# A change to a kernel

A Trainium2 kernel in raw Bass. Each change is traced through the code before it is run; then its result is given, and at the end why.

## The inputs

From the reference program:

~~~python
kernel_name = 'mk_gnn_ffn_d1_gnn_r8_6b59af'
~~~

The reference program's inputs, by name, type and shape:

~~~text
x: float32 [1250, 512]
src: int32 [20000]
dst: int32 [20000]
L0_gnn_Wq: float32 [512, 2048]
L0_gnn_bq: float32 [2048]
L0_gnn_Wk: float32 [512, 2048]
L0_gnn_bk: float32 [2048]
L0_gnn_Wv: float32 [512, 2048]
L0_gnn_bv: float32 [2048]
L0_gnn_Wskip: float32 [512, 2048]
L0_gnn_bskip: float32 [2048]
L0_gnn_Wlin: float32 [2048, 512]
L0_gnn_blin: float32 [512]
L0_gnn_gamma: float32 [512]
L0_gnn_beta: float32 [512]
L0_ffn_and_w1: float32 [160, 160]
L0_ffn_and_b1: float32 [160]
L0_ffn_and_w2: float32 [160, 160]
L0_ffn_and_b2: float32 [160]
L0_ffn_or_w1: float32 [160, 160]
L0_ffn_or_b1: float32 [160]
L0_ffn_or_w2: float32 [160, 160]
L0_ffn_or_b2: float32 [160]
L0_ffn_xor_w1: float32 [160, 160]
L0_ffn_xor_b1: float32 [160]
L0_ffn_xor_w2: float32 [160, 160]
L0_ffn_xor_b2: float32 [160]
~~~

## The kernel

This version passes the check below. Parts that the changes do not touch are left out, as marked.

~~~python
from contextlib import ExitStack
import numpy as np
import concourse.bass as bass
from concourse import mybir
F32 = mybir.dt.float32
F32R = mybir.dt.float32r
BF16 = mybir.dt.bfloat16
F16 = mybir.dt.float16
I32 = mybir.dt.int32
U16 = mybir.dt.uint16
U8 = mybir.dt.uint8
ALU = mybir.AluOpType
ACT = mybir.ActivationFunctionType
AX_X = mybir.AxisListType.X
N = 1250
E = 20000
D = 512
H = 4
P = 128
R = 128
NT = -(-N // R)
ER = 125
ET = E // ER
KC = D // P
# ... lines 25 to 28 left out
NS = -(-N // P)
# ... lines 30 to 33 left out
LAST_ROWS = N - (NS - 1) * P
SPARE = 2 * ER
RESULTS = 3
RING = 13
MARGIN = 2
SCALE = 1.0 / float(np.sqrt(D))
MASKED = 1.0e30
# ... lines 41 to 46 stand in the diff
FEAT_ROWS = 3 * OPS * ROW_FEAT
Z_LOW = 80
ROUND = 12582912.0
LO_HI_OUT = 80
G_PROD, M_PROD, K_PROD = range(3)
LAST_G = 3 * (H - 1)
# ... lines 53 to 89 left out
def graph_layer(nc, x, src, dst, weights, bias_cols, blin, gamma, beta, mlp_w1, mlp_w2, mlp_b2, out):
    mats = nc.dram_tensor("products", [2 * H, P, 2, KC, D], F32).ap()
    regrouped = nc.dram_tensor("regrouped", [2, P, Q, NS * QR], F32).ap()
    with ExitStack() as ctx:
        at = [(nc.sbuf_base + 511) // 512 * 512]
        sizes = {F32: 4, F32R: 4, I32: 4, BF16: 2, F16: 2, U16: 2}
        def put(name, shape, dt):
            t = nc.alloc_sbuf_tensor_at(name, shape, dt, offset=at[0])
            at[0] += (int(np.prod(shape[1:])) * sizes[dt] + 31) // 32 * 32
            return t
        def sem(name):
            return ctx.enter_context(nc.semaphore(name))
        xT_at = at[0]
        xT = [put(f"xT_{s}", [P, KC, XW], F32R) for s in ("hi", "lo")]
        first_at = at[0]
        count = put("count", [P, NT, PLANES * NP], U16)
        aside_at = first_at + (NT - X_ASIDE) * PLANES * NP * 2
        acc_at = at[0]
        acc = put("acc", [P, NT, D], F32)
# ... lines 109 to 125 left out
        nib_id = put("nib_id", [P, 16], F32)
# ... lines 127 to 136 left out
        at[0] = (at[0] + 511) // 512 * 512
        arena = at[0]
        opnd = [[put(f"opnd{i}_{s}", [P, KC, D], F32R) for s in ("hi", "lo")] for i in range(4)]
        stage = [put(f"stage{i}", [P, KC, D], F32) for i in range(2)]
        prod_parts = put("prod_parts", [P, 2, KC, D], F32R)
        prod = [prod_parts[:, s] for s in range(2)]
        ring_at = at[0]
# ... lines 144 to 148 left out
        edge_p_at = at[0]
# ... lines 150 to 166 left out
        rows = stage[0][0:4, 2, :]
        cd_rows = stage[1][0:2 * H].rearrange("p k n -> p (k n)")[:, 0:XW]
        assert at[0] <= nc.sbuf_usable_end, at[0] - nc.sbuf_usable_end
        at[0] = ring_at
        srow_bc = put("srow_bc", [P, D], F32)
        assert at[0] <= ring_at + 2 * RING * NP, at[0] - ring_at
        at[0] = edge_p_at
        vrow_bc = put("vrow_bc", [P, D], F32)
        assert at[0] <= edge_p_at + 2 * 4 * ET + 4 * NP, at[0] - edge_p_at
        at[0] = xT_at
        early = [put(f"early{i}", [P, KC, D], F32) for i in range(2)]
        assert at[0] <= first_at, at[0] - first_at
        at[0] = (aside_at + 31) // 32 * 32
        x_aside = put("x_aside", [P, X_ASIDE, D], F32)
        assert at[0] <= acc_at, at[0] - acc_at
        at[0] = first_at
        feat3 = put("feat3", [P, 3, OPS, ROW_FEAT], F32R)
        featT = put("featT", [FEAT_ROWS, R], F32R)
# ... lines 185 to 190 stand in the diff
        mbuf = put("mbuf", [P, 2, KC, D], F32R)
        gbuf = put("gbuf", [P, 2, KC, D], F32R)
        tT = put("tT", [P, 2, KC, T_SLOTS, P], F32R)
        pT = put("pT", [P, 2, NS, P], F32R)
        y = put("y", [P, 2, NS, D], F32R)
        maskb = put("maskb", [P, N], BF16)
        prob = [put(f"prob{i}", [P, XW], F32) for i in range(2)]
        whole = put("whole", [P, Q, NS, QR], F32)
        assert at[0] <= nc.sbuf_usable_end, at[0] - nc.sbuf_usable_end
        at[0] = arena
        gamma_bc = put("gamma_bc", [P, D], F32)
        beta_bc = put("beta_bc", [P, D], F32)
        w2_bc = put("w2_bc", [P, OPS * HID], F32)
        w1_parts = put("w1_parts", [FEAT_ROWS, 2, OPS * HID], F32R)
        b2_bc = put("b2_bc", [P, OPS], F32)
        xres = [put(f"xres{i}", [P, D], F32) for i in range(2)]
        centred = put("centred", [P, D], F32)
        tail_end = at[0]
        at[0] = tail_end - 2 * 4 * D
        w1_raw = put("w1_raw", [FEAT_ROWS, 2, OPS * HID], F32)
# ... lines 211 to 216 stand in the diff
        ps_r = ctx.enter_context(nc.psum_tensor("ps_r", [P, 2, BANK], F32))
        wbank = [ps_t[:, 0, :], ps_t[:, 1, :], ps_o[:, :], ps_r[:, 0, :]]
        ps_brow = ps_r[0:4, 1, :]
        ps_uv = ps_s[0:2 * H, BANK:3 * BANK].rearrange("p (a n) -> p a n", a=2)
        ps_uvT = [ps_s[:, BANK * (1 + a):BANK * (1 + a) + KC * 2 * H] for a in range(2)]
        ps_bcast = [ps_s[0:R, 2 * BANK:3 * BANK], ps_r[0:R, 1, :]]
        ps_cd = ps_s[0:R, 0:NT * 2 * H].rearrange("p (t s h) -> p t h s", s=2, h=H)
        ps_cc = ps_s[0:R, NT * 2 * H:NT * 2 * H + H]
        ps_total = ps_s[0:1, BANK:BANK + NT * SUMS]
        s_bits, s_top, s_nib = small[0:R, 0:64], small[0:R, 64:68], small[0:R, 68:72]
        s_w = [small[0:R, 72 + OPS * i:72 + OPS * i + OPS] for i in range(2)]
        s_gate = [small[0:R, 78 + i:79 + i] for i in range(2)]
        s_b2 = [small[0:R, 80 + i:81 + i] for i in range(2)]
        s_act, s_flag, s_part = small[0:R, 82:83], small[0:R, 83:86], small[0:R, 86:89]
# ... lines 231 to 237 stand in the diff
        early_in = [sem(f"early_in{i}") for i in range(2)]
        prod_out = [sem(f"prod_out{i}") for i in range(KC)]
        dve_step, pool_step, tail_step = sem("dve_step"), sem("pool_step"), sem("tail_step")
        ids_ready, consts_ready = sem("ids_ready"), sem("consts_ready")
        hi_ready = [sem(f"hi_ready{i}") for i in range(2)]
        split_ready = [sem(f"split_ready{i}") for i in range(2)]
# ... lines 244 to 261 left out
        rot_done, rot_hi, rot_free = sem("rot_done"), sem("rot_hi"), sem("rot_free")
# ... lines 263 to 267 left out
        stored, whole_in = sem("stored"), sem("whole_in")
        out_ps, acc_ready = sem("out_ps"), sem("acc_ready")
        h_mean, h_square, h_rstd = sem("h_mean"), sem("h_square"), sem("h_rstd")
        xb_ready, res_ready = sem("xb_ready"), sem("res_ready")
        z_mean, z_square, z_rstd, z_scale = sem("z_mean"), sem("z_square"), sem("z_rstd"), sem("z_scale")
        rows_marked, w1_ready = sem("rows_marked"), sem("w1_ready")
# ... lines 274 to 280 stand in the diff
        def feat_bank(t):
# ... lines 282 to 287 stand in the diff
            return early[n - 2] if n in (2, 3) else stage[n % 2]
        def last_use(n):
            h, m = divmod(n, 5)
            return 3 * h + (0, 0, 1, 2, 2)[m]
        t_jobs = {2: [(1, 0), (1, 1)], 3: [(1, 2), (1, 3)], 5: [(2, 0)], 7: [(2, 1)]}
        next_jobs = {NT: [(0, 0), (0, 1)], NT + 1: [(0, 2), (0, 3)]}
# ... lines 294 to 303 left out
        LAST_T = fill["t", t_jobs[7][-1]]
# ... lines 305 to 322 left out
        def rot(h, local):
            return 4 + 20 * h + local
        @block.sync
        def _(sp):
            for k in range(KC):
                for n in range(2):
                    sp.dma_start(stage[n][:, k, :], weights[n][0][:, k, :]).then_inc(first_in[n][k], 16)
            sp.dma_start(bcol[:], bias_cols).then_inc(bias_in, 16)
            for n in (3, 2):
                sp.dma_start(early[n - 2][:], weights[n][0]).then_inc(early_in[n - 2], 16)
            for i, ends in enumerate((src, dst)):
                for a, w in EDGE_ROWS:
                    sp.dma_start(edge_i[a:a + w, i, :], ends[a:a + w, :]).then_inc(edges_in, 16)
            full = R * (NT - 1)
            x_tiles = x[0:full, :].rearrange("(t p) n -> p t n", p=R)
            sp.dma_start(x_aside[:], x_tiles[:, 0:X_ASIDE, :]).then_inc(x_in, 16)
            sp.dma_start(acc[:, X_ASIDE:NT - 1, :], x_tiles[:, X_ASIDE:NT - 1, :]).then_inc(x_in, 16)
            sp.wait_ge(pads_ready, 1)
            sp.dma_start(acc[0:LAST_ROWS, NT - 1, :], x[full:N, :]).then_inc(x_in, 16)
            for n in range(4, 5 * H):
                if n < 6:
                    sp.wait_ge(first_lo, 2 * KC)
                else:
                    sp.wait_ge(split_ready[n % 2], n // 2 - 1)
                sp.dma_start(stage[n % 2][:], weights[n % 5][n // 5]).then_inc(stage_in[n % 2], 16)
            sp.wait_ge(onehot_used, uses_before(NT, 0))
            sp.dma_start(srow_bc[0:R, :], blin.partition_broadcast(R)).then_inc(blin_in, 16)
            sp.wait_ge(prod_done, 12 * H)
            for i in range(KC):
                sp.wait_ge(prod_out[i], 32 * H)
            sp.dma_start(gbuf[:].bitcast(F32), mats[0]).then_inc(g_in, 16)
            sp.dma_start(mbuf[:].bitcast(F32), mats[1]).then_inc(m_in, 16)
            def regroup(h, d):
                n = NT * h + d
                sp.wait_ge(turned, n + 1)
                to = regrouped[d % 2].rearrange("(r a) q c -> q a r c", r=Q)
                for q in range(Q):
                    part = prob[1][QR * q:QR * q + QR, :].rearrange("p (r c) -> p r c", r=Q)
                    sp.dma_start(to[q], part).then_inc(stored, 16)
                sp.wait_ge(stored, 16 * Q * (n + 1))
                sp.wait_ge(pt_free, 2 * n + 1)
                sp.dma_start(whole[:].rearrange("p q k b -> p (q k b)"),
                             regrouped[d % 2].rearrange("p q c -> p (q c)")).then_inc(whole_in, 16)
            with sp.Fori(0, H - 1) as h:
                for d in range(NT):
                    regroup(h, d)
                    if d == 1:
                        sp.wait_ge(rot_done, rot(h, LAST_Y + 1))
                        sp.dma_start(mbuf[:].bitcast(F32), mats[bass.ds(2 * h + 3, 1)][0]).then_inc(m_in, 16)
                    if d == 7:
                        sp.wait_ge(rot_done, rot(h, LAST_T + 1))
                        sp.dma_start(gbuf[:].bitcast(F32), mats[bass.ds(2 * h + 2, 1)][0]).then_inc(g_in, 16)
            for d in range(2):
                regroup(H - 1, d)
            sp.wait_ge(rot_done, rot(H - 1, LAST_Y + 1))
            sp.dma_start(gamma_bc[0:R, :], gamma.partition_broadcast(R)).then_inc(tail_in, 16)
            sp.dma_start(beta_bc[0:R, :], beta.partition_broadcast(R)).then_inc(tail_in, 16)
            sp.dma_start(w2_bc[0:R, :], mlp_w2.partition_broadcast(R)).then_inc(tail_in, 16)
            sp.dma_start(b2_bc[0:R, :], mlp_b2.partition_broadcast(R)).then_inc(tail_in, 16)
# ... lines 382 to 391 stand in the diff
                if d >= 4:
                    store(d - 4)
                if d < NT - 1:
                    regroup(H - 1, d)
# ... lines 396 to 403 stand in the diff
        @block.gpsimd
        def _(pool):
            nc.gpsimd.iota(node_id[0:ER, :], [[1, XW]], base=0, channel_multiplier=0,
                           allow_small_or_imprecise_dtypes=True).then_inc(ids_ready, 1)
            nc.gpsimd.memset(ones[:], 1.0).then_inc(pool_step, 1)
            nc.gpsimd.memset(ident[:], 0.0).then_inc(pool_step, 1)
# ... lines 410 to 418 left out
            nc.gpsimd.iota(nib_id[0:R, :], [[1, 16]], base=int(ROUND), channel_multiplier=0,
# ... lines 420 to 429 left out
            def link(ins):
                steps[0] += 1
                ins.then_inc(pool_step, 1)
                pool.wait_ge(pool_step, steps[0])
            def factors(t, ready):
                link(nc.gpsimd.tensor_scalar(veps[0:R, t], mv[0:R, t, 1], EPS, None, ALU.add))
                link(nc.gpsimd.tensor_tensor(rstd[0:R, t], veps[0:R, t], eps_pow[0:R, t], ALU.pow))
                link(nc.gpsimd.tensor_tensor(nmr[0:R, t], mv[0:R, t, 0], rstd[0:R, t], ALU.mult))
                nc.gpsimd.tensor_scalar(nmr[0:R, t], nmr[0:R, t], -1.0, None, ALU.mult).then_inc(ready, 1)
# ... lines 439 to 446 left out
            link(nc.gpsimd.memset(row_mask[:, 0:1], 1.0))
            for base, way in ((-OPS * ROW_FEAT, 1), (2 * OPS * ROW_FEAT - 1, -1)):
                link(nc.gpsimd.affine_select(out=row_mask[:, 0:1], in_=row_mask[:, 0:1], compare_op=ALU.is_ge,
                                             fill=0.0, base=base, pattern=[[0, 1]], channel_multiplier=way))
            nc.gpsimd.tensor_scalar(row_mask[:, 1:2], row_mask[:, 0:1], -1.0, 1.0, ALU.mult,
                                    ALU.add).then_inc(rows_marked, 1)
            def inverse_spread(t, square, ready):
                link(nc.gpsimd.tensor_scalar(veps[0:R, t:t + 1], stats[0:R, t, square:square + 1], 1.0 / D, EPS,
                                             ALU.mult, ALU.add))
                nc.gpsimd.tensor_tensor(rstd[0:R, t:t + 1], veps[0:R, t:t + 1], eps_pow[0:R, t:t + 1],
                                        ALU.pow).then_inc(ready, 1)
            def h_factor(t):
                pool.wait_ge(h_square, t + 1)
                inverse_spread(t, 1, h_rstd)
            def z_factors(t):
# ... lines 462 to 464 left out
                nc.gpsimd.tensor_scalar(stats[0:R, t, 4:5], rstd[0:R, t:t + 1], 1.0, None, ALU.add)
                nc.gpsimd.tensor_scalar(nmr[0:R, t:t + 1], mv[0:R, t, 1:2], rstd[0:R, t:t + 1], -1.0,
                                        ALU.mult, ALU.mult).then_inc(z_scale, 1)
            def choice(t):
                z, w = z_low[t % 2], s_w[t % 2]
                pool.wait_ge(z_low_ready, t + 1)
                link(nc.gpsimd.tensor_scalar(s_flag, z[0:R, 1:4], 0.5, None, ALU.is_gt))
                nc.gpsimd.tensor_copy(w[:, 0:1], s_flag[:, 0:1])
                link(nc.gpsimd.tensor_scalar(s_act, s_flag[:, 0:1], -1.0, 1.0, ALU.mult, ALU.add))
                link(nc.gpsimd.tensor_tensor(w[:, 1:2], s_act, s_flag[:, 1:2], ALU.mult))
                nc.gpsimd.tensor_tensor(w[:, 2:3], s_act, w[:, 1:2], ALU.subtract).then_inc(choice_ready, 1)
# ... lines 476 to 492 stand in the diff
                if d >= 3:
                    choice(d - 3)
                    gates(d - 3)
# ... lines 496 to 515 stand in the diff
                for n in operands(p):
                    if n % 2 == odd:
                        if n == 3:
                            act.wait_ge(diag_ready, 1)
                        elif n == 2:
                            act.wait_ge(early_in[odd], 16)
                        else:
# ... lines 523 to 542 left out
            def save_product_hi(p, i):
                h, kind = divmod(p, 3)
                if kind == K_PROD:
                    if h == 0:
                        act.wait_ge(prod_done, 4 * p + i + 1)
                        act.wait_ge(prod_free, 4 * p + i)
                        nc.scalar.activation(acc[:, i, :], wbank[bank_of("P", p, i)], ACT.Copy).then_inc(prod_free, 1)
                    if h == H - 1:
                        act.wait_ge(prod_free, 4 * p + i + 1)
                        act.wait_ge(prod_out[i], 32 * H)
                        nc.scalar.activation(prod[0][:, i, :], acc[:, i, :], ACT.Copy).then_inc(prod_hi, 1)
# ... lines 554 to 595 left out
            def rotating_hi(h, local, kind, a):
                r = rot(h, local)
                act.wait_ge(rot_done, r + 1)
# ... lines 599 to 628 left out
            def h_squares(t):
                act.wait_ge(acc_ready, NT * H + t + 1)
                nc.scalar.activation(mv[0:R, t, 0:1], stats[0:R, t, 0:1], ACT.Copy, scale=1.0 / D).then_inc(h_mean, 1)
                act.wait_ge(h_mean, t + 1)
                nc.scalar.activation(junk[0:R, :], acc[0:R, t, :], ACT.Square, scale=-1.0, bias=mv[0:R, t, 0:1],
                                     accum_out=stats[0:R, t, 1:2]).then_inc(h_square, 1)
            def z_squares(t):
                act.wait_ge(res_ready, t + 1)
                nc.scalar.activation(mv[0:R, t, 1:2], stats[0:R, t, 2:3], ACT.Copy, scale=1.0 / D).then_inc(z_mean, 1)
                act.wait_ge(z_mean, t + 1)
                nc.scalar.activation(junk[0:R, :], acc[0:R, t, :], ACT.Square, scale=-1.0, bias=mv[0:R, t, 1:2],
                                     accum_out=stats[0:R, t, 3:4]).then_inc(z_square, 1)
            def scale_rows(t):
                act.wait_ge(z_scale, t + 1)
                act.wait_ge(z_low_ready, t + 1)
                nc.scalar.activation(acc[0:R, t, :], acc[0:R, t, :], ACT.Identity, scale=stats[0:R, t, 4:5],
                                     bias=nmr[0:R, t:t + 1]).then_inc(o_scaled, 1)
# ... lines 646 to 673 left out
            def last_head(h):
                for t in range(NT - 2):
                    rotating_hi(h, t, "y", t)
                for d in range(NT):
# ... lines 678 to 692 left out
                    if d >= 2:
                        h_squares(d - 2)
                        z_squares(d - 2)
                last_high(h, 0)
                last_high(h, 1)
                scale_rows(NT - 3)
# ... lines 699 to 708 stand in the diff
                head(h)
            last_head(H - 1)
        @block.vector
        def _(dve):
            steps = [0]
            def link(ins):
                steps[0] += 1
                ins.then_inc(dve_step, 1)
                dve.wait_ge(dve_step, steps[0])
            def split_lo(p, odd):
                for n in operands(p):
                    if n % 2 == odd:
                        dve.wait_ge(hi_ready[odd], n // 2)
                        nc.vector.tensor_tensor(opnd[n % 4][1][:], raw(n)[:], opnd[n % 4][0][:].bitcast(F32),
                                                ALU.subtract).then_inc(split_ready[odd], 1)
            def onehots(some):
                for t in some:
# ... lines 726 to 729 left out
                    nc.vector.tensor_scalar(onehot_src[i][0:ER, 0:NP], node_id[0:ER, 0:NP],
                                            edge_p[0:ER, 0, t:t + 1], edge_p[0:ER, 1, t:t + 1],
                                            ALU.is_equal, ALU.mult)
                    a, w = R * windows_of(t)[0], R * len(windows_of(t))
                    nc.vector.tensor_scalar(onehot_dst[i][0:ER, 0:w], node_id[0:ER, a:a + w],
                                            edge_f[0:ER, 1, t:t + 1], None,
                                            ALU.is_equal).then_inc(onehot_ready, 1)
# ... lines 737 to 743 left out
            def skip_lo(i):
                dve.wait_ge(prod_hi, 8 * H + i + 1)
                nc.vector.tensor_tensor(prod[1][:, i, :], acc[:, i, :], prod[0][:, i, :].bitcast(F32),
                                        ALU.subtract).then_inc(ksplit_ready, 1)
            def save_product(p, some):
                h, kind = divmod(p, 3)
                for i in some:
# ... lines 751 to 753 left out
                    if kind == K_PROD:
                        a = acc[:, i, :]
                        nc.vector.tensor_tensor(a, wbank[bank_of("P", p, i)], a, ALU.add).then_inc(prod_free, 1)
                        continue
                    dve.wait_ge(prod_hi, 4 * (2 * h + kind) + i + 1)
                    ins = nc.vector.tensor_tensor(prod[1][:, i, :], wbank[bank_of("P", p, i)], prod[0][:, i, :].bitcast(F32),
                                                  ALU.subtract)
                    ins.then_inc(prod_free, 1)
            def edge_places():
                dve.wait_ge(edges_in, 32 * len(EDGE_ROWS))
                dve.wait_ge(ids_ready, 1)
                link(nc.vector.tensor_copy(edge_f[0:ER], edge_i[0:ER]))
                source, place = edge_f[0:ER, 0, :], at_plane[0:ER, :]
                link(nc.vector.tensor_scalar(place, source, -float(NP // 2), 1.0 / NP, ALU.add, ALU.mult))
                link(nc.vector.tensor_scalar(place, place, ROUND, None, ALU.add))
                link(nc.vector.tensor_scalar(place, place, ROUND, None, ALU.subtract))
                nc.vector.scalar_tensor_tensor(out=edge_p[0:ER, 0, :], in0=place, scalar=-float(NP), in1=source,
                                               op0=ALU.mult, op1=ALU.add)
                link(nc.vector.tensor_scalar(weight_i[0:ER, :], place, 4 * 2.0 ** 23, ONE_BITS, ALU.mult, ALU.add))
# ... lines 773 to 782 left out
            def turned_lo(t):
                dve.wait_ge(xt_hi, t + 1)
                nc.vector.tensor_tensor(xT[1][:, :, R * t:R * t + R],
                                        wbank[bank_of("T", t)].rearrange("p (k r) -> p k r", k=KC),
                                        xT[0][:, :, R * t:R * t + R].bitcast(F32),
                                        ALU.subtract).then_inc(xt_free, 1)
# ... lines 789 to 792 left out
            nc.vector.memset(acc[LAST_ROWS // 32 * 32:P, NT - 1, :], 0.0).then_inc(pads_ready, 1)
            for k in range(KC):
                for n in range(2):
                    dve.wait_ge(first_hi, 2 * k + n + 1)
                    nc.vector.tensor_tensor(opnd[n][1][:, k, :], stage[n][:, k, :], opnd[n][0][:, k, :].bitcast(F32),
                                            ALU.subtract).then_inc(first_lo, 1)
            dve.wait_ge(early_in[1], 16)
            dve.wait_ge(consts_ready, 1)
            for k in range(KC):
                diagonal = early[1][:, k, P * k:P * k + P]
                ins = nc.vector.tensor_tensor(diagonal, diagonal, ident[:], ALU.add)
# ... lines 804 to 806 left out
            for b in range(4):
# ... lines 808 to 814 left out
                link(nc.vector.tensor_copy(hi, both))
                link(nc.vector.tensor_tensor(lo, both, hi.bitcast(F32), ALU.subtract))
            link(nc.vector.tensor_tensor(bprod[:], bcol[:, 0, :], bcol[:, 1, :], ALU.mult))
            nc.vector.tensor_reduce(bsum[:], bprod[:].rearrange("p (h k) -> p h k", h=H), AX_X,
                                    ALU.add).then_inc(bias_parts, 1)
            split_lo(1, 1)
            for job in JOBS:
# ... lines 822 to 829 left out
                if p == LAST_G + 2 and i == 0:
                    dve.wait_ge(uvT_done, 1)
                    link(nc.vector.tensor_reduce(g0[:].rearrange("p h k -> p k h"), ps_uvT[1].rearrange(
                        "p (k h s) -> p k h s", k=KC, s=2), AX_X, ALU.add))
                    link(nc.vector.tensor_reduce(u_full[:], ps_uvT[0].rearrange("p (k h s) -> p k h s", k=KC, s=2),
                                                 AX_X, ALU.add))
                    link(nc.vector.tensor_copy(u_parts[:, :, 0, :], u_full[:]))
                    nc.vector.tensor_tensor(u_parts[:, :, 1, :], u_full[:], u_parts[:, :, 0, :].bitcast(F32),
                                            ALU.subtract).then_inc(g0_ready, 1)
# ... lines 839 to 854 left out
                if p == 3 * H - 1:
                    if i == 1:
                        dve.wait_ge(brow_done, 1)
                        nc.vector.tensor_copy(rows, ps_brow).then_inc(brow_saved, 1)
# ... lines 859 to 869 left out
            link(nc.vector.tensor_reduce(cd[0:R], ps_cd, AX_X, ALU.add))
            nc.vector.tensor_tensor(cd[0:R], cd[0:R], cconst[0:R, :].unsqueeze(1).broadcast_to([R, NT, H]),
                                    ALU.add).then_inc(cd_ready, 1)
            dve.wait_ge(total_done, 1)
            link(nc.vector.tensor_reduce(bytesum[:], ps_total.rearrange("p (t b) -> p b t", b=SUMS), AX_X,
                                         ALU.add))
            nc.vector.tensor_scalar(bytesum[:, SUMS - 1:], bytesum[:, SUMS - 1:], 1.0e6, None,
                                    ALU.mult).then_inc(pt_free, 1)
            dve.wait_ge(pt_free, 1)
            link(nc.vector.tensor_reduce(total[:], bytesum[:], AX_X, ALU.add))
            link(nc.vector.tensor_scalar(total[:], total[:], float(E), None, ALU.not_equal))
# ... lines 881 to 884 left out
            nc.vector.tensor_tensor(srow_bc[0:R, :], ps_bcast[1], srow_bc[0:R, :],
                                    ALU.add).then_inc(bcast_saved, 1)
            link(nc.vector.tensor_reduce(rowsum[0:R, :], planesum[0:R, :, 0:SUMS - 1], AX_X, ALU.add))
            dve.wait_ge(total_ready, 1)
            missed = dve.value_load(total_i[0:1, 0:1], min_val=0, max_val=1)
            with dve.If(missed > 0):
                for d in range(NT):
                    def rows_again(t):
                        nc.vector.tensor_scalar(again_src[0:ER, :], node_id[0:ER, 0:N],
                                                edge_f[0:ER, 0, bass.ds(t, 1)], None, ALU.is_equal)
                        nc.vector.tensor_scalar(onehot_dst[0][0:ER, 0:R], node_id[0:ER, R * d:R * d + R],
                                                edge_f[0:ER, 1, bass.ds(t, 1)], None,
                                                ALU.is_equal).then_inc(again_ready, 1)
# ... lines 898 to 902 left out
                    nc.vector.tensor_reduce(rowsum[0:R, d:d + 1], ps_s[0:R, 0:N], AX_X, ALU.add)
# ... lines 904 to 908 left out
            for t in range(NT):
                dve.wait_ge(skip_done, t + 1)
                bank = ps_o[0:R, :] if t % 2 == 0 else ps_r[0:R, 0, :]
                nc.vector.scalar_tensor_tensor(out=acc[0:R, t, :], in0=vrow_bc[0:R, :], scalar=has[0:R, t:t + 1],
                                               in1=bank, op0=ALU.mult, op1=ALU.add).then_inc(skip_free, 1)
                dve.wait_ge(skip_free, t + 1)
                nc.vector.tensor_tensor(acc[0:R, t, :], acc[0:R, t, :], srow_bc[0:R, :],
                                        ALU.add).then_inc(acc_ready, 1)
            def rotating_lo(h, local, kind, a):
                dve.wait_ge(rot_hi, rot(h, local) + 1)
                if kind == "y":
                    nc.vector.tensor_tensor(y[:, 1, a, :], ps_r[:, local % 2, :],
                                            y[:, 0, a, :].bitcast(F32), ALU.subtract).then_inc(rot_free, 1)
# ... lines 922 to 924 left out
                for j, c in enumerate(parts):
                    ins = nc.vector.scalar_tensor_tensor(
                        out=t_slice(1, c, g), in0=t_bank(local, g, j),
                        scalar=g0_col(head, c), in1=t_slice(0, c, g).bitcast(F32),
                        op0=ALU.add, op1=ALU.subtract)
                ins.then_inc(rot_free, 1)
            def peaks(h, d):
# ... lines 932 to 937 left out
                nc.vector.tensor_tensor_reduce(at_prob, ps_s[0:R, 0:N], maskb[0:R, :], 1.0, -0.1 * MASKED,
                                               ALU.subtract, ALU.max, top[0:R, d:d + 1]).then_inc(top_ready, 1)
                dve.wait_ge(top_ready, n + 2)
                nc.vector.tensor_tensor(shift[0:R, d:d + 1], top[0:R, d:d + 1], cd_col(h, d),
                                        ALU.add).then_inc(shift_ready, 1)
                dve.wait_ge(shift_ready, n + 1)
                nc.vector.tensor_scalar(nbias[0:R, d:d + 1], cd_col(h, d), shift[0:R, d:d + 1],
                                        SCALE, ALU.subtract, ALU.mult).then_inc(nbias_ready, 1)
            def weigh(h, d):
                n = NT * h + d
                dve.wait_ge(exp_done, n + 1)
                nc.vector.tensor_tensor_reduce(at_prob, at_prob, count[0:R, d, 0:N], 1.0, 0.0, ALU.mult, ALU.add,
# ... lines 950 to 961 left out
            def half_low(h, d, g):
                a, b = HALVES[g]
                dve.wait_ge(pt_hi, 2 * (NT * h + d) + g + 1)
                nc.vector.tensor_tensor(pT[:, 1, a:b, :].rearrange("p k (q b) -> p k q b", q=Q),
                                        whole[:, :, a:b, :].rearrange("p q k b -> p k q b"),
                                        pT[:, 0, a:b, :].rearrange("p k (q b) -> p k q b", q=Q).bitcast(F32),
                                        ALU.subtract).then_inc(pt_free, 1)
# ... lines 969 to 971 left out
            def last_low(h, g):
                a, b = HALVES[g]
                dve.wait_ge(pt_hi, 2 * (NT * h + NT - 1) + g + 1)
                nc.vector.tensor_tensor(pT[:, 1, a:b, :].rearrange("p k r -> p (k r)"), ps_s[:, P * a:P * b],
                                        pT[:, 0, a:b, :].rearrange("p k r -> p (k r)").bitcast(F32),
                                        ALU.subtract).then_inc(pt_free, 1)
            def add_out(h, d, last):
# ... lines 979 to 982 left out
                nc.vector.scalar_tensor_tensor(out=acc[0:R, d, :], in0=out_bank(d, last)[0:R, :], scalar=zinv[0:R, d:d + 1],
                                               in1=acc[0:R, d, :], op0=ALU.mult, op1=ALU.add,
# ... lines 985 to 990 left out
            def split_w1():
# ... lines 992 to 996 left out
                chain(nc.vector.tensor_tensor(w1_raw[:], w1_raw[:], w1_parts[:].bitcast(F32), ALU.subtract))
                chain(nc.vector.tensor_scalar(w1_parts[:], w1_parts[:].bitcast(F32), row_mask[:, 1:2], None,
                                              ALU.mult))
                nc.vector.scalar_tensor_tensor(out=w1_parts[:], in0=w1_raw[:], scalar=row_mask[:, 0:1],
                                               in1=w1_parts[:].bitcast(F32), op0=ALU.mult,
                                               op1=ALU.add).then_inc(w1_ready, 1)
            def centre(t):
                dve.wait_ge(h_mean, t + 1)
                if t:
                    dve.wait_ge(res_ready, t)
                chain(nc.vector.scalar_tensor_tensor(out=centred[0:R, :], in0=acc[0:R, t, :], scalar=mv[0:R, t, 0:1],
                                                     in1=gamma_bc[0:R, :], op0=ALU.subtract, op1=ALU.mult))
            def residual(t):
# ... lines 1010 to 1016 stand in the diff
                dve.wait_ge(z_rstd, t + 1)
                nc.vector.tensor_scalar(z[0:R, :], acc[0:R, t, 0:Z_LOW], mv[0:R, t, 1:2], rstd[0:R, t:t + 1],
                                        ALU.subtract, ALU.mult).then_inc(z_low_ready, 1)
                dve.wait_ge(z_low_ready, t + 1)
                flags = z[0:R, 1:4].unsqueeze(1)
                chain(nc.vector.scalar_tensor_tensor(out=s_bits, in0=z[0:R, 16:80], scalar=0.5,
                                                     in1=bits_w[0:R, :], op0=ALU.is_gt, op1=ALU.mult))
                nc.vector.tensor_copy(feats[0:R, 0:2, 4:10].rearrange("p s (r f) -> p s r f", r=2),
                                      flags.unsqueeze(1).broadcast_to([R, 2, 2, 3]))
                chain(nc.vector.tensor_reduce(s_top, s_bits.rearrange("p (g j) -> p g j", g=4), AX_X, ALU.max))
                chain(nc.vector.tensor_scalar(s_nib, s_top, -1.0, 16.0, ALU.mult, ALU.add))
                nc.vector.tensor_tensor(feats[0:R, 2, 4:10].rearrange("p (r f) -> p r f", r=2),
                                        flags.broadcast_to([R, 2, 3]),
                                        feats[0:R, 0, 4:10].rearrange("p (r f) -> p r f", r=2).bitcast(F32),
                                        ALU.subtract)
                chain(nc.vector.scalar_tensor_tensor(out=feats[0:R, 0:2, 0:4],
# ... lines 1033 to 1038 stand in the diff
                nc.vector.tensor_tensor(feat3[0:R],
# ... lines 1040 to 1045 stand in the diff
                    nc.vector.scalar_tensor_tensor(out=ps_hid[r], in0=ps_hid[r], scalar=0.0, in1=w2_bc[0:R, :],
                                                   op0=ALU.max, op1=ALU.mult,
                                                   accum_out=s_sel[t % 2][:, r:r + 1]).then_inc(hid_free, 1)
            def results(t):
                sel_ = s_sel[t % 2]
                dve.wait_ge(hid_free, 2 * (t + 1))
                dve.wait_ge(gate_ready, t + 1)
                chain(nc.vector.tensor_scalar(sel_, sel_, s_b2[t % 2], 0.0, ALU.add, ALU.max))
                chain(nc.vector.tensor_scalar(sel_, sel_, 15.0, ROUND, ALU.min, ALU.add))
                for r in range(2):
                    ins = nc.vector.tensor_scalar(hot[:, 16 * r:16 * r + 16], nib_id[0:R, :],
                                                  sel_[:, r:r + 1], s_gate[t % 2], ALU.is_equal, ALU.mult)
                chain(ins)
# ... lines 1059 to 1065 stand in the diff
            def head(h):
                for t in range(NT - 2):
                    rotating_lo(h, t, "y", t)
                for d in range(NT + 2):
                    if d < NT:
                        peaks(h, d)
# ... lines 1072 to 1078 left out
                        add_out(h, d - 2, False)
                    if 0 <= d - 1 < NT:
                        whole_low(h, d - 1)
            def last_head(h):
                for t in range(NT - 2):
                    rotating_lo(h, t, "y", t)
# ... lines 1085 to 1091 stand in the diff
                        rotating_lo(h, local, "t", (g, half, h))
                    if d < 2:
                        rotating_lo(h, fill["y", NT - 2 + d], "y", NT - 2 + d)
                    if d >= 2:
                        add_out(h, d - 2, True)
                    if d >= 1:
                        whole_low(h, d - 1)
                    if d == 2:
                        split_w1()
                        dve.wait_ge(w1_ready, 1)
                    if d >= 2:
                        centre(d - 2)
                        residual(d - 2)
                    if d >= 3:
# ... lines 1106 to 1112 stand in the diff
                half_low(h, NT - 2, 1)
                centre(NT - 3)
                dots(NT - 4)
# ... lines 1116 to 1135 stand in the diff
                head(h)
            last_head(H - 1)
        @block.tensor
        def _(pe):
            def mm3(out_, a, b, start, stop):
                nc.tensor.matmul(out_, a[0], b[0], start=start, stop=False)
# ... lines 1142 to 1186 left out
            def uv_parts(h, wq, wk):
                if h == 0:
                    pe.wait_ge(bias_parts, 1)
                for a, (w, b) in enumerate(((wq, 1), (wk, 0))):
                    for k in range(KC):
                        at = 2 * H * (KC * h + k)
                        for s in range(2):
                            ins = nc.tensor.matmul(ps_uv[:, a, :], bpad[:, b, at:at + 2 * H], w[s][:, k, :],
# ... lines 1195 to 1253 left out
            nc.tensor.matmul(ps_bcast[0], sel[:, 0, :], rows, start=True, stop=True)
            nc.tensor.matmul(ps_bcast[1], sel[:, 1, :], rows, start=True, stop=True).then_inc(bcast_done, 1)
# ... lines 1256 to 1286 left out
            def score_side(h, local, g, part_, first=False):
                r = rot(h, local)
# ... lines 1289 to 1297 left out
                ins.then_inc(rot_done, 1)
            def values(h, local, t):
                pe.wait_ge(rot_free, rot(h, local) - 1)
# ... lines 1301 to 1303 left out
                ins.then_inc(rot_done, 1)
            def scores(h, d, cols):
                n = NT * h + d
                if cols[0] == 0:
                    pe.wait_ge(top_ready, n + 1)
                    if d == 0:
                        pe.wait_ge(rot_free, rot(h, 0))
                    if d in (4, 8):
                        pe.wait_ge(rot_free, rot(h, fill["t", t_jobs[d - 1][-1]] + 1))
# ... lines 1313 to 1325 left out
            def hidden(t):
                pe.wait_ge(w1_ready, 1)
                pe.wait_ge(featT_ready, t + 1)
                for r in range(2):
                    if t:
                        pe.wait_ge(hid_free, 2 * t + r - 1)
# ... lines 1332 to 1340 left out
            def outputs(h, d, last=False, turns={}, hids={}):
# ... lines 1342 to 1345 left out
                if d == 0:
                    pe.wait_ge(rot_free, rot(h, LAST_Y + 1))
# ... lines 1348 to 1358 left out
            pe.wait_ge(g_in, 16)
# ... lines 1360 to 1366 left out
            def head(h):
                pe.wait_ge(m_in, 16 * (h + 1))
                for t in range(NT - 2):
                    values(h, t, t)
                for d in range(NT + 2):
                    if d < NT:
                        scores(h, d, [0, 1, 2])
                    for local, g, part_ in side_fills(False, d):
                        if g == 0:
                            pe.wait_ge(g_in, 16 * (h + 2))
# ... lines 1377 to 1381 left out
            def last_head(h):
                pe.wait_ge(m_in, 16 * (h + 1))
# ... lines 1384 to 1407 left out
def kernel(**inputs):
# ... lines 1409 to 1412 left out
    def rows_first(w):
        return np.ascontiguousarray(w.reshape(H, KC, P, D).transpose(0, 2, 1, 3))
# ... lines 1415 to 1444 left out
    out = nc.dram_tensor("out_0", (N, D), F32, kind="ExternalOutput").ap()
# ... lines 1446 to 1448 left out
    return r.results[0]["out_0"]
~~~

## The check

Each version is built for the chip and then run in the instruction-level simulator with its race detector on. The run must end, and the outputs must be finite and agree with the reference within bounds. A version can fail by a data race, a semaphore race, a deadlock, NaN or inf, wrong values, a read of memory that it has not written, or a refusal by the build. The simulator fills memory that was never written with NaN and refuses most reads of bytes that still belong to an earlier tile.

## Change 1, to the kernel above

~~~diff
--- before.py
+++ after.py
@@ -41,6 +41,7 @@
 EPS = 1e-5
 BANK = 512
 HID = 160
+BY_POOL = NT - 2
 FEAT = 6
 OPS = 3
 ROW_FEAT = 2 * FEAT
@@ -185,6 +186,7 @@
         feats = put("feats", [P, 3, ROW_FEAT], F32R)
         z_low = [put(f"z_low{i}", [P, Z_LOW], F32) for i in range(2)]
         junk = put("junk", [P, D], BF16)
+        hot_pool = put("hot_pool", [P, 32], F32)
         assert at[0] <= first_at + 2 * 2 * PLANES * NP, at[0] - first_at
         at[0] = arena
         tail_at = at[0]
@@ -211,6 +213,8 @@
         assert at[0] <= tail_end
         at[0] = tail_end
         assert at[0] <= arena + 2 * KC * D * 4, at[0] - arena
+        at[0] = arena + 2 * KC * D * 4
+        xres_last = put("xres_last", [P, D], F32)
         ps_s = ctx.enter_context(nc.psum_tensor("ps_s", [P, 3 * BANK], F32))
         ps_t = ctx.enter_context(nc.psum_tensor("ps_t", [P, 2, BANK], F32))
         ps_o = ctx.enter_context(nc.psum_tensor("ps_o", [P, BANK], F32))
@@ -231,7 +235,7 @@
         s_sel, hot = [small[0:R, 90 + 2 * i:92 + 2 * i] for i in range(2)], small[0:R, 96:128]
         x_in, edges_in, bias_in, tail_in = sem("x_in"), sem("edges_in"), sem("bias_in"), sem("tail_in")
         blin_in = sem("blin_in")
-        g_in, m_in, xres_in, out_done = sem("g_in"), sem("m_in"), [sem(f"xres_in{i}") for i in range(2)], sem("out_done")
+        g_in, m_in, xres_in, out_done = sem("g_in"), sem("m_in"), [sem(f"xres_in{i}") for i in range(3)], sem("out_done")
         stage_in = [sem(f"stage_in{i}") for i in range(2)]
         first_in = [[sem(f"first_in{n}_{k}") for k in range(KC)] for n in range(2)]
         first_hi, first_lo, diag_ready = sem("first_hi"), sem("first_lo"), sem("diag_ready")
@@ -274,7 +278,7 @@
         z_low_ready, choice_ready, gate_ready = sem("z_low_ready"), sem("choice_ready"), sem("gate_ready")
         feat_ready, featT_done, featT_ready = sem("feat_ready"), sem("featT_done"), sem("featT_ready")
         hid_done, hid_free = sem("hid_done"), sem("hid_free")
-        o_scaled, o_ready = sem("o_scaled"), sem("o_ready")
+        o_scaled, o_ready, o_pool = sem("o_scaled"), sem("o_ready"), sem("o_pool")
         block = ctx.enter_context(nc.Block())
         ps_feat = ps_s[0:FEAT_ROWS, NS * P:NS * P + R]
         ps_hid = [ps_t[0:R, r, 0:OPS * HID] for r in range(2)]
@@ -282,6 +286,8 @@
             return ps_o[0:FEAT_ROWS, 0:R] if t >= NT - 3 else ps_feat
         def out_bank(d, last):
             return ps_r[:, d - (NT - 2), :] if last and d >= NT - 2 else ps_o[:, :]
+        def x_row(t):
+            return xres_last if t == NT - 1 else xres[t % 2]
         def x_tile(t):
             return x_aside[0:R, t, :] if t < X_ASIDE else acc[0:R, t, :]
         def raw(n):
@@ -382,10 +388,14 @@
             sp.dma_start(w1_raw[:], mlp_w1).then_inc(tail_in, 16)
             def load_x(t):
                 rows = min(R, N - R * t)
-                sp.dma_start(xres[t % 2][0:rows, :], x[R * t:R * t + rows, :]).then_inc(xres_in[t % 2], 16)
+                sp.dma_start(x_row(t)[0:rows, :],
+                             x[R * t:R * t + rows, :]).then_inc(xres_in[2 if t == NT - 1 else t % 2], 16)
             def store(t):
                 rows = min(R, N - R * t)
-                sp.wait_ge(o_ready, t + 1)
+                if t == BY_POOL:
+                    sp.wait_ge(o_pool, 1)
+                else:
+                    sp.wait_ge(o_ready, t + 1 if t < BY_POOL else t)
                 sp.dma_start(out[R * t:R * t + rows, :], acc[0:rows, t, :]).then_inc(out_done, 16)
             load_x(0)
             for d in range(2, NT):
@@ -396,8 +406,12 @@
                 if d == 2:
                     sp.wait_ge(w1_ready, 1)
                     load_x(1)
-                sp.wait_ge(res_ready, d - 1)
-                load_x(d)
+                if d < NT - 1:
+                    sp.wait_ge(res_ready, d - 1)
+                    load_x(d)
+                if d == NT - 2:
+                    sp.wait_ge(rot_done, rot(H - 1, LAST_T + 1))
+                    load_x(NT - 1)
             for t in range(NT - 4, NT):
                 store(t)
             sp.wait_ge(out_done, 16 * NT)
@@ -476,17 +490,31 @@
             def gates(t):
                 z, w, gate, b2 = z_low[t % 2], s_w[t % 2], s_gate[t % 2], s_b2[t % 2]
                 pool.wait_ge(choice_ready, t + 1)
-                link(nc.gpsimd.tensor_tensor(s_act, w[:, 2:3], s_flag[:, 2:3], ALU.mult))
-                link(nc.gpsimd.tensor_tensor(s_act, s_act, w[:, 2:3], ALU.subtract))
-                nc.gpsimd.tensor_tensor(s_part, w, b2_bc[0:R, :], ALU.mult)
+                nc.gpsimd.tensor_scalar(s_act, s_flag[:, 2:3], w[:, 2:3], w[:, 2:3], ALU.mult, ALU.subtract)
                 nc.gpsimd.tensor_scalar(gate, z[0:R, 0:1], 0.5, 2.0, ALU.is_ge, ALU.mult)
-                link(nc.gpsimd.tensor_scalar(s_act, s_act, 1.0, None, ALU.add))
-                nc.gpsimd.tensor_tensor(gate, s_act, gate, ALU.mult)
-                link(nc.gpsimd.tensor_tensor(b2, s_part[:, 0:1], s_part[:, 1:2], ALU.add))
-                nc.gpsimd.tensor_tensor(b2, b2, s_part[:, 2:3], ALU.add).then_inc(gate_ready, 1)
+                link(nc.gpsimd.tensor_tensor(s_part, w, b2_bc[0:R, :], ALU.mult))
+                nc.gpsimd.tensor_scalar(gate, s_act, 1.0, gate, ALU.add, ALU.mult)
+                nc.gpsimd.tensor_scalar(b2, s_part[:, 0:1], s_part[:, 1:2], s_part[:, 2:3], ALU.add,
+                                        ALU.add).then_inc(gate_ready, 1)
+            def results(t):
+                sel_ = s_sel[t % 2]
+                pool.wait_ge(hid_free, 2 * (t + 1))
+                pool.wait_ge(gate_ready, t + 1)
+                link(nc.gpsimd.tensor_scalar(sel_, sel_, s_b2[t % 2], 0.0, ALU.add, ALU.max))
+                link(nc.gpsimd.tensor_scalar(sel_, sel_, 15.0, ROUND, ALU.min, ALU.add))
+                for r in range(2):
+                    ins = nc.gpsimd.tensor_scalar(hot_pool[0:R, 16 * r:16 * r + 16], nib_id[0:R, :],
+                                                  sel_[:, r:r + 1], s_gate[t % 2], ALU.is_equal, ALU.mult)
+                link(ins)
+                pool.wait_ge(o_scaled, t + 1)
+                o = acc[0:R, t, LO_HI_OUT:LO_HI_OUT + 32]
+                nc.gpsimd.tensor_tensor(o, o, hot_pool[0:R, :], ALU.add).then_inc(o_pool, 1)
             def add_beta(t):
-                pool.wait_ge(xres_in[t % 2], 16 * (t // 2 + 1))
-                xb = xres[t % 2][0:R, :]
+                if t == NT - 1:
+                    pool.wait_ge(xres_in[2], 16)
+                else:
+                    pool.wait_ge(xres_in[t % 2], 16 * (t // 2 + 1))
+                xb = x_row(t)[0:R, :]
                 nc.gpsimd.tensor_tensor(xb, xb, beta_bc[0:R, :], ALU.add).then_inc(xb_ready, 1)
             add_beta(0)
             for d in range(2, NT):
@@ -496,20 +524,22 @@
                 if d > 2:
                     add_beta(d - 1)
                 h_factor(d - 2)
+                if d == NT - 1:
+                    add_beta(NT - 1)
                 z_factors(d - 2)
                 if d == 2:
                     add_beta(1)
             choice(NT - 3)
             gates(NT - 3)
             h_factor(NT - 2)
-            add_beta(NT - 1)
             z_factors(NT - 2)
+            h_factor(NT - 1)
             choice(NT - 2)
             gates(NT - 2)
-            h_factor(NT - 1)
             z_factors(NT - 1)
             choice(NT - 1)
             gates(NT - 1)
+            results(NT - 2)
         @block.scalar
         def _(act):
             def split_hi(p, odd):
@@ -699,10 +729,10 @@
                 h_squares(NT - 2)
                 feat_copy(NT - 3)
                 z_squares(NT - 2)
+                h_squares(NT - 1)
                 scale_rows(NT - 2)
+                z_squares(NT - 1)
                 feat_copy(NT - 2)
-                h_squares(NT - 1)
-                z_squares(NT - 1)
                 scale_rows(NT - 1)
                 feat_copy(NT - 1)
             with act.Fori(0, H - 1) as h:
@@ -1010,7 +1040,7 @@
                 dve.wait_ge(h_rstd, t + 1)
                 dve.wait_ge(xb_ready, t + 1)
                 nc.vector.scalar_tensor_tensor(out=acc[0:R, t, :], in0=centred[0:R, :], scalar=rstd[0:R, t:t + 1],
-                                               in1=xres[t % 2][0:R, :], op0=ALU.mult, op1=ALU.add,
+                                               in1=x_row(t)[0:R, :], op0=ALU.mult, op1=ALU.add,
                                                accum_out=stats[0:R, t, 2:3]).then_inc(res_ready, 1)
             def features(t):
                 z = z_low[t % 2]
@@ -1033,6 +1063,7 @@
                                                      in0=s_top.unsqueeze(1).broadcast_to([R, 2, 4]), scalar=0.0,
                                                      in1=s_nib.unsqueeze(1).broadcast_to([R, 2, 4]),
                                                      op0=ALU.is_gt, op1=ALU.mult))
+            def choose(t):
                 dve.wait_ge(choice_ready, t + 1)
                 if t:
                     dve.wait_ge(featT_done, t)
@@ -1040,6 +1071,9 @@
                                         feats[0:R].bitcast(F32).unsqueeze(2).broadcast_to([R, 3, OPS, ROW_FEAT]),
                                         s_w[t % 2].unsqueeze(1).unsqueeze(3).broadcast_to([R, 3, OPS, ROW_FEAT]),
                                         ALU.mult).then_inc(feat_ready, 1)
+            def chosen_features(t):
+                features(t)
+                choose(t)
             def dots(t):
                 for r in range(2):
                     dve.wait_ge(hid_done, 2 * t + r + 1)
@@ -1059,7 +1093,7 @@
                 dve.wait_ge(o_scaled, t + 1)
                 o = acc[0:R, t, LO_HI_OUT:LO_HI_OUT + 32]
                 nc.vector.tensor_tensor(o, o, hot, ALU.add).then_inc(o_ready, 1)
-                dve.wait_ge(o_ready, t + 1)
+                dve.wait_ge(o_ready, t + 1 if t < BY_POOL else t)
             for c in range(KC):
                 rotating_lo(0, c - KC, "t", (0, c, 0))
             link(nc.vector.memset(prob[0][:, N:XW], 0.0))
@@ -1085,7 +1119,7 @@
                 for d in range(NT - 1):
                     peaks(h, d)
                     if d >= 3:
-                        features(d - 3)
+                        chosen_features(d - 3)
                     weigh(h, d)
                     turn(h, d)
                     for local, g, half in side_fills(True, d):
@@ -1106,7 +1140,7 @@
                         dots(d - 3)
                         results(d - 3)
                 peaks(h, NT - 1)
-                features(NT - 4)
+                chosen_features(NT - 4)
                 weigh(h, NT - 1)
                 half_low(h, NT - 2, 0)
                 add_out(h, NT - 3, True)
@@ -1116,20 +1150,20 @@
                 residual(NT - 3)
                 results(NT - 4)
                 last_low(h, 0)
-                features(NT - 3)
+                chosen_features(NT - 3)
                 add_out(h, NT - 2, True)
                 last_low(h, 1)
                 centre(NT - 2)
                 residual(NT - 2)
                 dots(NT - 3)
-                features(NT - 2)
+                results(NT - 3)
                 add_out(h, NT - 1, True)
                 centre(NT - 1)
-                results(NT - 3)
+                features(NT - 2)
                 residual(NT - 1)
+                choose(NT - 2)
+                chosen_features(NT - 1)
                 dots(NT - 2)
-                features(NT - 1)
-                results(NT - 2)
                 dots(NT - 1)
                 results(NT - 1)
             with dve.Fori(0, H - 1) as h:
~~~

### Trace

1. Hunks, in order.
- `BY_POOL = NT - 2` = 8, with NT = 10.
- `hot_pool` [P,32] F32 goes after `junk`, before the assert.
- `xres_last` [P,512] F32 goes at `arena + 2*KC*D*4` = arena+16384.
- `xres_in` becomes three semaphores, and `o_pool` and `x_row` are new.
- SP: `load_x`, `store`, and the tail loop with an early load of tile 9.
- Pool: shorter `gates`, new `results`, `add_beta` for tile 9, and a new tail order.
- ACT: `h_squares(9)` and `z_squares(9)` move earlier.
- DVE: `residual` reads `x_row(t)`, `features` is split into `features` and `choose`, `o_ready` counts change, and the tail is reordered.

2. Space for `hot_pool`. From first_at: feat3 432→448, featT 512, feats 144→160, z_low 2*320, junk 1024, total 2784; adding 128 gives 2912. The assert allows 4*PLANES*NP. `count[0:R, d, 0:N]` needs PLANES*NP ≥ 1250, so the bound is at least 5000. It fits. The bytes lie under `count` tile 1, whose last read is `weigh(H-1, 1)`. Pool writes them only after `hid_free` 18, far later in DVE order.

3. What does `xres_last` overlap? `tail_at = at[0]` at arena is followed by mbuf, 2*4*512*4 = 16384 bytes, then gbuf. So `xres_last` is the first 2048 bytes per partition of gbuf. Tail tensors stop at arena+16384 by the assert. The readers of gbuf are the PE "t" jobs, and the last head has no next-head jobs to feed. SP runs `sp.wait_ge(rot_done, rot(H - 1, LAST_T + 1))` before `load_x(NT - 1)`. The loop version uses the same count to release gbuf for its next load, and `LAST_T` is the last own-head t job, (2,1). The PE body for it is left out; the printed numbering closes the reuse.

4. Rows 98..127 of `xres_last`. `rows = min(128, 1250-1152)` = 98, but `add_beta(9)` reads and writes `[0:R]`, all 128. Is that unwritten memory? gbuf was filled on all 128 partitions by `sp.dma_start(gbuf[:].bitcast(F32), ...)`, so those bytes are finite product values. Ordering: g_in → PE → rot_done → SP → xres_in[2] → Pool. These rows give finite normalised values and 0/1 flags; they are rows beyond N, and `store(9)` writes only 98 rows. The previous code read stale rows there too, but stale rows of its own tensor; now they were written under the name gbuf. The bytes are written and ordered, so a small risk remains only if the simulator tracks names.

5. Semaphore counts.
- xres_in[0]: tiles 0,2,4,6,8; the wait for 8 is 16*5 = 80, correct. xres_in[1]: tiles 1,3,5,7; the wait for 7 is 64. xres_in[2]: 16.
- xb_ready: Pool order is 0,1,2,...,8 (d=9), then 9. `residual(t)` waits t+1, correct.
- o_ready: DVE `results` runs for 0..7 and 9, nine increments. `store(7)` waits 8, `store(9)` waits 9, and DVE's own wait for t=9 is 9. `store(8)` waits o_pool 1, which has one incrementer.
- `load_x(8)` still waits res_ready 7, after `residual(6)` read xres[0]. Tile 9 has its own buffer, so the removed res_ready 8 wait is not needed for it.

6. `gates`. Old s_act = w2*flag − w2; new `tensor_scalar(s_act, flag, w2, w2, mult, subtract)` is the same. gate = (s_act+1)*gate, and b2 = (p0+p1)+p2. Operands are [R,1] F32 scalars in SBUF. Are s_act and gate ready when read? The linked `s_part` instruction follows both and is waited on, and each core works on its own partitions, so its completion comes after theirs. The old code covered its unlinked `gate` and `s_part` writes in this way. The final b2 increment follows the gate write on the same engine, so DVE sees both. The next `choice` rewrites s_flag and s_act only after further linked instructions.

7. Reuse of the paired small buffers in the new order. `choice(8)`/`gates(8)` write index 0 after z_low_ready 9 from `features(8)`, which follows `results(6)` and `choose(6)` on DVE. `choice(9)`/`gates(9)` write index 1 after z_low_ready 10, following `results(7)` and `choose(7)`. `features(9)` overwrites z_low[1] after `results(7)` waited gate_ready 8. `feats` from `features(8)` is consumed by `choose(8)` before `features(9)`. s_sel[0] is written by `dots(8)`, then by Pool after hid_free 18; `dots(9)` touches s_sel[1] only.

8. Pool `results(8)`. hid_free 18 is met by both rounds of `dots(8)`, gate_ready 9 by `gates(8)`, and o_scaled 9 by `scale_rows(8)`. `nib_id` was written by Pool at the start. `hot_pool` is written in two halves and linked before the add. All operands are SBUF, none in PSUM. The arithmetic matches DVE's; column range 80:112 of acc tile 8 has no other writer then.

9. Deadlock walk over the tail. DVE: dots(7), results(7), add_out(9), centre(9), features(8), residual(9), choose(8), features(9)+choose(9), dots(8), dots(9), results(9).
- results(7): gate_ready 8 comes from Pool's `gates(7)`, o_scaled 8 from `scale_rows(7)` before `h_squares(8)`.
- centre(9): h_mean 10 from ACT, whose earlier waits include res_ready 9 and featT_done 8, both available.
- features(8): z_rstd 9 from `z_factors(8)`, before Pool blocks on h_square 10.
- residual(9): h_rstd 10 from Pool `h_factor(9)`, needing only `h_squares(9)`; xb_ready 10 was issued earlier.
- choose(8): choice_ready 9 follows `features(8)`.
- ACT `scale_rows(8)` needs z_scale 9 and z_low_ready 9, then `z_squares(9)` needs res_ready 10; all are before choose(8). `feat_copy(8)` then follows choose(8).
- features(9): z_rstd 10 follows Pool `gates(8)` and `z_square` 10.
- choose(9): featT_done 9, after feat_ready 9.
- dots(8): PE `hidden(8)` needs hid_free 15 and 16, already given by dots(7); `hidden(9)` needs 17 and 18 from dots(8).
No cycle is visible.

10. One open place: `add_out(9)` now precedes `choose(8)`. If PE waited for feat_ready 9 inside `outputs(9)`, through its `turns` argument, this would lock. Those PE lines are left out, so nothing is claimed from them.

11. Early `add_beta(9)` in Pool's d=9 trip. It waits for SP's d=8 trip: res_ready 7, i.e. `residual(6)` in DVE's d=8 trip, and rot_done for an already issued job. Pool's work for tile 6 h and z factors is in its own d=8 trip, before this. It cannot cycle.

12. Reads and writes of acc tile 9. `h_squares(9)` follows acc_ready 50; `residual(9)` overwrites only after h_rstd 10, hence after h_square 10. `scale_rows` still waits for z_low_ready. `junk` is only ever written by ACT.

13. Weighing. No printed line gives a race, a miscount or a wrong value. The riskiest access is `xres_last` over gbuf, closed by the SP wait on `rot(H - 1, LAST_T + 1)`. Remaining doubts are the unseen PE tail and the name of the stale rows 98..127. The forecast is a pass.

Verdict before the run: it passes the check (chance of passing: 79 in 100).

### Result

The version read memory that it had not written, or went out of bounds.

~~~text
RuntimeError: Attempt to read data for sbuf tensor xres_last_163 (id: 120) accessed memory that's potentially conflicting with
  - gbuf_146 (line 98, 
~~~

## Trying a fix

Step 4 found it: `add_beta(9)` reads 128 rows of `xres_last`, of which 98..127 were never loaded and still belong to `gbuf_146`, named before the message is cut. A second load can write those 30 rows.

~~~diff
--- before.py
+++ after.py
@@ -413,4 +413,5 @@
                     sp.wait_ge(rot_done, rot(H - 1, LAST_T + 1))
                     load_x(NT - 1)
+                    sp.dma_start(xres_last[LAST_ROWS:R, :], x[0:R - LAST_ROWS, :]).then_inc(xres_in[2], 16)
             for t in range(NT - 4, NT):
                 store(t)
@@ -512,5 +513,5 @@
             def add_beta(t):
                 if t == NT - 1:
-                    pool.wait_ge(xres_in[2], 16)
+                    pool.wait_ge(xres_in[2], 32)
                 else:
                     pool.wait_ge(xres_in[t % 2], 16 * (t // 2 + 1))
~~~

Both loads follow the `rot_done` wait, write disjoint rows 0..97 and 98..127, and together raise `xres_in[2]` to the 32 that Pool awaits. All 128 rows are then written and finite, and `store(9)` still writes 98. No space or semaphore is added. The remaining risk is a fault that the first one hid, chiefly the unseen PE waits around `outputs(9)` against `choose(8)`, or the new Pool chain in `gates`. Chance of passing: 82 in 100.

The patched version passed the check.

The pass confirms that the unloaded rows 98 to 127 were the fault, and it shows no second one; the patched version was not run on a chip. The patch cures it: the second load writes those rows under their own name. It costs one small DMA, which `add_beta(9)` also awaits. The load is not the only way: a Pool memset ordered after `rot_done` and before the load should also serve. That the `rot_done` wait comes after the last PE read of `gbuf` rests on PE lines left out here, and on the race detector, which reported nothing in the patched run. The early load stays, and no run tested the other hunks alone.

## Why change 1 failed

The deciding rule comes from the stated check: most reads are refused while their bytes still belong to an earlier tile, and waits do not change that. Before the change, tile 9 used `xres[1]`, whose full loads had filled every row.

On a chip only padding rows would differ. They hold finite, ordered `gbuf` data, the printed row work is per partition, and `store` writes 98 rows.

The trace in hindsight. Step 4 went wrong. It found the exact rows and the exact overlay, then wrote "The bytes are written and ordered, so a small risk remains only if the simulator tracks names." The stated check refuses "bytes that still belong to an earlier tile", so the name was the question, not a leftover doubt. Finite values and semaphore order answered a different one, whether a chip is harmed.

The same step noted that the old code read rows "of its own tensor" and did not use it. The loads for tiles 1, 3, 5 and 7 had given `xres[1]` that protection, and a fresh buffer with a single 98-row load removed it. Putting `[0:rows, :]` in `load_x` beside `[0:R, :]` in `add_beta` would have shown it before any run.

Step 13 repeated the error by calling `xres_last` closed by the `rot_done` wait, which orders the overlay but gives it no owner. The counts of step 5 hold for the failing version; in the patched version `xres_in[2]` reaches 32.

To carry over. When a partial last tile moves from a reused buffer to a new one laid over another tensor, compare the partitions written under the new name with those every reader takes. For this check, a wait on the old tensor's last reader does not cover rows that are read but never written under the new name.
